# A change to a kernel

A Trainium2 kernel in raw Bass. Each change is traced through the code before it is run; then its result is given, and at the end why.

## The inputs

The reference program's inputs, by name, type and shape:

~~~text
x: float32 [32, 128, 128]
ctx_1024: float32 [32, 77, 128]
L0_attn_Wq: float32 [1024, 128]
L0_attn_Wk: float32 [1024, 128]
L0_attn_Wv: float32 [1024, 128]
L0_attn_Wg: float32 [8, 128]
L0_attn_bg: float32 [8]
L0_attn_Wdl: float32 [96, 128]
L0_attn_Lparam: float32 [8, 12]
L0_attn_Wo: float32 [128, 1024]
L0_attn_ln_g: float32 [128]
L0_attn_ln_b: float32 [128]
L0_xattn_Wq: float32 [128, 128]
L0_xattn_bq: float32 [128]
L0_xattn_Wk: float32 [128, 128]
L0_xattn_bk: float32 [128]
L0_xattn_Wv: float32 [128, 128]
L0_xattn_bv: float32 [128]
L0_xattn_Wo: float32 [128, 128]
L0_xattn_bo: float32 [128]
L0_ffn_norm_weight: float32 [128]
L0_ffn_gate_w: float32 [8, 128]
L0_ffn_w1: float32 [8, 256, 128]
L0_ffn_b1: float32 [8, 256]
L0_ffn_w2: float32 [8, 128, 256]
L0_ffn_b2: float32 [8, 128]
L1_attn_Wqkv: float32 [384, 128]
L1_attn_Wout: float32 [128, 128]
L1_attn_Wpos: float32 [16, 4]
L1_attn_coeffs: float32 [4, 101]
L1_xattn_ln_gamma: float32 [128]
L1_xattn_ln_beta: float32 [128]
L1_xattn_w_q: float32 [128, 1024]
L1_xattn_w_kv: float32 [128, 2048]
L1_xattn_w_out: float32 [1024, 128]
L1_xattn_b_out: float32 [128]
L1_xattn_gate: float32 [1]
L1_ffn_router_w: float32 [16, 128]
L1_ffn_gate_up_proj: float32 [16, 128, 256]
L1_ffn_down_proj: float32 [16, 128, 128]
L1_ffn_shared_gate_w: float32 [512, 128]
L1_ffn_shared_up_w: float32 [512, 128]
L1_ffn_shared_down_w: float32 [128, 512]
~~~

## The kernel

This version passes the check below. Parts that the changes do not touch are left out, as marked.

~~~python
from contextlib import ExitStack
import numpy as np
import concourse.bass as bass
from concourse import mybir
F32 = mybir.dt.float32
BF16 = mybir.dt.bfloat16
U32 = mybir.dt.uint32
ALU = mybir.AluOpType
ACT = mybir.ActivationFunctionType
AX = mybir.AxisListType
P = 128
BATCH = 32
T = 128
D = 128
M = 77
G = 4
GROUPS = BATCH // G
GT = G * T
GM = G * M
# ... lines 20 to 39 left out
class Core:
# ... lines 41 to 45 left out
        self.ident = self.sbuf("ident", [P, P])
# ... lines 47 to 50 left out
        self.bank = ctx.enter_context(nc.psum_tensor("bank", [P, 8, 512], F32))
    def sbuf(self, name, shape, dtype=F32):
        return self.ctx.enter_context(self.nc.sbuf_tensor(name, shape, dtype))
    def semaphore(self, name):
# ... lines 55 to 75 left out
class Moments:
    def __init__(self, core, sbuf, name, eps=LN_EPS):
        self.core, self.nc, self.eps = core, core.nc, eps
        self.stats = sbuf(name + "_stats", [P, G, 6])
        self.moments = sbuf(name + "_moments", [P, G, 2])
        self.variance = sbuf(name + "_variance", [P, G])
        self.rstd = sbuf(name + "_rstd", [P, G])
        self.moments_ready = core.semaphore(name + "_moments_ready")
        self.variance_ready = core.semaphore(name + "_variance_ready")
        self.rstd_ready = core.semaphore(name + "_rstd_ready")
# ... lines 86 to 108 left out
class Norm(Moments):
    def __init__(self, core, sbuf, name):
        super().__init__(core, sbuf, name)
        self.xn = sbuf(name + "_xn", [P, G, D])
        self.xnT = sbuf(name + "_xnT", [P, GT])
        self.xn_ready = core.semaphore(name + "_xn_ready")
        self.flipped = core.semaphore(name + "_flipped")
        self.xnT_ready = core.semaphore(name + "_xnT_ready")
    def source(self, i):
# ... lines 118 to 132 left out
        self.core, self.loads, self.landed, self.count = core, [], {}, {}
    def load(self, stage, name, shape, source, dtype=F32):
        if stage not in self.landed:
            self.landed[stage] = self.core.ctx.enter_context(self.core.nc.semaphore(f"{stage}_weights_landed"))
            self.count[stage] = 0
        tile = self.core.sbuf(name, shape, dtype)
        self.loads.append((stage, tile, source))
        self.count[stage] += 16
        return tile
    def start_loads(self, sp, wanted):
        for stage, tile, source in self.loads:
# ... lines 144 to 147 left out
TB = P // LEVELS
NB = T // TB
# ... lines 150 to 177 left out
def stage1(nc, core, w, scratch):
    with ExitStack() as local:
        core.local = local
        def sbuf(name, shape, dtype=F32):
            return local.enter_context(nc.sbuf_tensor(name, shape, dtype))
# ... lines 183 to 186 left out
        qT = sbuf("s1_qT", [P, G * NB, H1, TB])
# ... lines 188 to 197 left out
        xnT = sbuf("s1_xnT", [P, GT])
# ... lines 199 to 204 left out
        xnT_ready = core.semaphore("s1_xnT_ready")
# ... lines 206 to 210 left out
        exp_ready = core.semaphore("s1_exp_ready")
# ... lines 212 to 227 left out
        x_ready = core.semaphore("s1_x_ready")
# ... lines 229 to 231 left out
        bank = core.bank
        LOGDECAY, LEVEL, SCORE, WORK = 0, 2, 4, 6
        PROJ = H1 + 2 * G
# ... lines 235 to 249 left out
        def keep(copy, k):
            source = bank[:, LOGDECAY + k % 2, :]
# ... lines 252 to 255 left out
        with nc.Block() as block:
# ... lines 257 to 343 left out
            def _(dve):
# ... lines 345 to 367 left out
                def turn(i, more):
# ... lines 369 to 372 left out
                    for n in range(G):
# ... lines 374 to 385 left out
                        for j in range(2):
                            dve.wait_ge(weight_ready, at(i, 2 * G, 2 * n + j + 1))
                            dve.wait_ge(score_done, at(i, 2 * G, 2 * n + j + 1))
                            nc.vector.tensor_tensor(
# ... lines 390 to 392 left out
                                ALU.mult).then_inc(aT_ready, 1)
# ... lines 394 to 406 left out
                    dve.wait_ge(x_ready, at(i, 1, 0))
# ... lines 408 to 417 left out
            def _(pe):
                def small_projections(i):
                    pe.wait_ge(ln.xnT_ready, at(i, 1, 1))
# ... lines 421 to 424 left out
                def project(i, banks):
                    for k in banks:
                        if k < 2:
                            pe.wait_ge(decay_ready, at(i, 2 * G, k - 1))
                        else:
                            pe.wait_ge(kept_by_vector if k % 2 else kept_by_scalar, at(i, PROJ // 2, k // 2))
# ... lines 431 to 457 left out
                def scores_of(i, n):
                    pe.wait_ge(xnT_ready, at(i, 1, 1))
# ... lines 460 to 472 left out
                def turn(i, more):
                    level_of(i, 0)
                    pe.wait_ge(kept_by_scalar, at(i, PROJ // 2, PROJ // 2))
                    pe.wait_ge(kept_by_vector, at(i, PROJ // 2, PROJ // 2))
# ... lines 477 to 499 left out
H = 16
HU = 8
U = G * H // HU
QUADS = 2 * U
SCORE, FLIP, WORK = 0, 4, 6
NORM_FLIP = U - 2
class Softmax:
    def __init__(self, core, sbuf, name, keys, bias=None, shares=False):
        self.core, self.nc, self.keys, self.bias, self.shares = core, core.nc, keys, bias, shares
        self.p = sbuf(name + "_p", [P, 2, HU, keys])
# ... lines 510 to 515 left out
        self.exp_ready = core.semaphore(name + "_exp_ready")
        self.p_flipped = core.semaphore(name + "_p_flipped")
        self.pT_ready = core.semaphore(name + "_pT_ready")
        self.weighed = core.semaphore(name + "_weighed")
# ... lines 520 to 525 left out
    def lower_by_vector(self, dve, i, u):
# ... lines 527 to 531 left out
        scores = self.core.bank[:, first:first + 2, 0:4 * self.keys].rearrange("p g (j m) -> p g j m", m=self.keys)
        dve.wait_ge(self.scored, at(i, U, u + 1))
        dve.wait_ge(self.p_flipped, at(i, QUADS, max(2 * u - 2, 0)))
        if self.bias is None:
# ... lines 536 to 538 left out
            nc.vector.tensor_tensor(p4, scores, peak.rearrange("p (g j) -> p g j", j=4).unsqueeze(3).to_broadcast(
                [P, 2, 4, self.keys]), ALU.subtract).then_inc(self.lowered, 1)
        else:
            h = HU * (u % 2)
            nc.vector.tensor_tensor(p.rearrange("p h m -> p (h m)"), scores.rearrange("p g j m -> p (g j m)"),
                                    self.bias[:, h:h + HU, :].rearrange("p h m -> p (h m)"),
                                    ALU.add).then_inc(self.biased, 1)
# ... lines 546 to 548 left out
            nc.vector.tensor_tensor(p, p, peak.unsqueeze(2).to_broadcast([P, HU, self.keys]),
                                    ALU.subtract).then_inc(self.lowered, 1)
    def banks_read(self):
        return self.lowered if self.bias is None else self.biased
    def exp_by_scalar(self, act, i, u):
        p = self.p[:, u % 2, :, :]
        act.wait_ge(self.lowered, at(i, U, u + 1))
        self.nc.scalar.activation(p, p, ACT.Exp).then_inc(self.exp_ready, 1)
    def share_by_vector(self, dve, i, u):
        nc = self.nc
        p = self.p[:, u % 2, :, :]
        dve.wait_ge(self.exp_ready, at(i, U, u + 1))
        nc.vector.tensor_reduce(self.total[:, u % 2, :], p, AX.X, ALU.add).then_inc(self.total_ready, 1)
# ... lines 562 to 564 left out
        nc.vector.tensor_tensor(p, p, self.inverse[:, u % 2, :].unsqueeze(2).to_broadcast([P, HU, self.keys]),
                                ALU.mult).then_inc(self.share_ready, 1)
    def flip_by_tensor(self, pe, i, u, norm=None):
        nc = self.nc
        pe.wait_ge(self.share_ready if self.shares else self.exp_ready, at(i, U, u + 1))
        for q in (2 * u, 2 * u + 1):
            pe.wait_ge(self.pT_ready, at(i, QUADS, max(q - 1, 0)))
            if norm is not None and q == 2 * NORM_FLIP:
                pe.wait_ge(norm.xnT_ready, at(i + 1, 1, 1))
            for j in range(4):
                last = nc.tensor.transpose(self.core.bank[0:self.keys, FLIP + q % 2, j * T:(j + 1) * T],
                                           self.p[:, u % 2, 4 * (q % 2) + j, :], self.core.ident[:, :])
            last.then_inc(self.p_flipped, 1)
    def pT_by_scalar(self, act, i, u):
        act.wait_ge(self.weighed, at(i, U, max(u - 1, 0)))
        for q in (2 * u, 2 * u + 1):
            h = 4 * (q % 2)
            act.wait_ge(self.p_flipped, at(i, QUADS, q + 1))
            self.nc.scalar.copy(self.pT[0:self.keys, u % 2, h:h + 4, :].rearrange("m h t -> m (h t)"),
                                self.core.bank[0:self.keys, FLIP + q % 2, :]).then_inc(self.pT_ready, 1)
DH = D // H
LANES = 4
LANE = P // LANES
STEP = LANE + DH
def narrow_constants():
    row = np.arange(P)[:, None] % LANE // DH
    return (row == np.arange(LANES)[None, :]).astype(np.float32)
def narrow_weights(w, a, s):
    t = {}
    for name in ("q", "k", "v", "o"):
        t[name] = w.load(s, f"w_{s}_{name}", [P, D], a[f"{s}_w{name}T"])
# ... lines 596 to 602 stand in the diff
def narrow_attention(nc, core, w, s, t, ctxT_dram=None, bias=None):
    cross = ctxT_dram is not None
    keys = M if cross else T
    scale = float(DH) ** -0.5
    with ExitStack() as local:
        core.local = local
        def sbuf(name, shape, dtype=F32):
            return local.enter_context(nc.sbuf_tensor(name, shape, dtype))
        stats = sbuf(s + "_stats", [P, G, 6])
# ... lines 612 to 617 stand in the diff
        qT = sbuf(s + "_qT", [P, GT])
        kT = sbuf(s + "_kT", [P, G, keys])
        own = sbuf(s + "_own", [P, 2, LANES, keys])
        p = sbuf(s + "_p", [P, 2, H, keys])
        peak = sbuf(s + "_peak", [P, 2, H])
        pT = sbuf(s + "_pT", [P, 2, H, T])
        v = sbuf(s + "_v", [P, G, LANES, LANES * STEP])
        ones = sbuf(s + "_ones", [P, LANES * STEP])
# ... lines 626 to 631 stand in the diff
        bq_ready = sem(s + "_bq_ready")
        stats_ready = sem(s + "_stats_ready")
# ... lines 634 to 657 stand in the diff
        out_done = sem(s + "_out_done")
        x_biased = sem(s + "_x_biased")
# ... lines 660 to 668 stand in the diff
                def _(sp):
                    for g in range(GROUPS):
                        if g:
                            sp.wait_ge(v_done, g)
                        sp.dma_start(source[:, :], ctxT_dram[:, g * GM:(g + 1) * GM]).then_inc(ctx_landed, 16)
            @block.gpsimd
# ... lines 675 to 687 stand in the diff
                                            kT[:, b % G, :].unsqueeze(1).to_broadcast([P, LANES, keys]),
                                            t["lane_of"][:, :].unsqueeze(2).to_broadcast([P, LANES, keys]),
                                            ALU.mult).then_inc(own_ready, 1)
                def lower(b):
                    for u in range(2):
                        pool.wait_ge(peak_ready, 2 * b + u + 1)
                        part = p[:, b % 2, HU * u:HU * (u + 1), :]
                        nc.gpsimd.tensor_tensor(
                            part, part, peak[:, b % 2, HU * u:HU * (u + 1)].unsqueeze(2).to_broadcast([P, HU, keys]),
                            ALU.subtract).then_inc(lowered, 1)
# ... lines 698 to 704 stand in the diff
                nc.gpsimd.memset(v[:, :, :, :], 0.0).then_inc(cleared, 1)
                pool.wait_ge(cleared, 2)
                nc.gpsimd.memset(ones[:, :].rearrange("p (j c) -> p j c", c=STEP)[:, :, 0:DH],
# ... lines 708 to 713 stand in the diff
                        own_of(b + 1)
                    if not cross:
                        lower(b)
# ... lines 717 to 769 stand in the diff
                    b, g = step - 1, step // G + 1
                    if b >= 0:
                        exp_of(b, 0)
# ... lines 773 to 788 stand in the diff
                    for n in range(G):
                        last = nc.vector.bn_stats(stats[:, n, :], core.x[:, g * G + n, :])
                    last.then_inc(stats_ready, 1)
                    dve.wait_ge(stats_ready, g + 1)
                    core.hold_vector()
# ... lines 794 to 822 stand in the diff
                        bias[:, HU * u:HU * (u + 1), :].rearrange("p h m -> p (h m)"), ALU.add).then_inc(biased, 1)
                def peak_of(b, u):
                    if cross:
                        part = scores_at(u).rearrange("p g (j m) -> p g j m", m=keys)
                        out = peak[:, b % 2, HU * u:HU * (u + 1)].rearrange("p (g j) -> p g j", j=LANES)
                    else:
                        dve.wait_ge(biased, 2 * b + u + 1)
                        part, out = p[:, b % 2, HU * u:HU * (u + 1), :], peak[:, b % 2, HU * u:HU * (u + 1)]
                        if b >= 2:
                            dve.wait_ge(lowered, 2 * (b - 2) + u + 1)
                    nc.vector.tensor_reduce(out, part, AX.X, ALU.max).then_inc(peak_ready, 1)
# ... lines 834 to 840 stand in the diff
                        peak[:, b % 2, HU * u:HU * (u + 1)].rearrange("p (g j) -> p g j", j=LANES).unsqueeze(
                            3).to_broadcast([P, 2, LANES, keys]), ALU.subtract).then_inc(lowered, 1)
                def soften(b):
                    dve.wait_ge(scored, b + 1)
                    if cross:
                        peak_of(b, 0)
# ... lines 847 to 854 left out
                def head_outputs(b):
                    dve.wait_ge(weighed, b + 1)
                    nc.vector.reciprocal(inverse[:, :], bank[:, SUMS, B:B + T]).then_inc(inverse_ready, 1)
                    dve.wait_ge(inverse_ready, b + 1)
                    if b >= 2:
                        dve.wait_ge(out_done, b - 1)
                    nc.vector.tensor_tensor(oT[:, b % 2, :], bank[:, SUMS, A:A + T], inverse[:, :],
                                            ALU.mult).then_inc(o_ready, 1)
                def add_to_x(b):
                    dve.wait_ge(out_done, b + 1)
# ... lines 865 to 916 stand in the diff
                    for r in range(LANES):
                        rows = slice(LANE * r, LANE * (r + 1))
                        last = nc.tensor.matmul(bank[:, SCORE + r, 0:LANES * keys],
                                                qT[rows, b % G * T:(b % G + 1) * T],
# ... lines 921 to 941 stand in the diff
                            for r in range(LANES):
                                last = nc.tensor.matmul(
                                    bank[LANE * r:LANE * (r + 1), SUMS, at_column:at_column + T], of_lane(r, j),
                                    pT[0:keys, b % 2, LANES * r + j, :], start=(j == 0), stop=(j == LANES - 1),
                                    tile_position=(0, LANE * r))
# ... lines 947 to 977 stand in the diff
    w.s3_norm = w.load("s3", "w_s3_norm", [P, 1], a["s3_norm"].unsqueeze(1))
    w.s3_gateT = w.load("s3", "w_s3_gateT", [P, E3], a["s3_gateT"])
    w.s3_w1T = w.load("s3", "w_s3_w1T", [P, E3 * HID], a["s3_w1T"])
    w.s3_b1 = w.load("s3", "w_s3_b1", [P, E3 * CHUNKS], a["s3_b1T"])
    w.s3_w2T = w.load("s3", "w_s3_w2T", [P, E3 * CHUNKS, D], a["s3_w2T"].rearrange("(c p) d -> p c d", p=P))
    w.s3_b2 = w.load("s3", "w_s3_b2", [E3, D], a["s3_b2"])
    w.s3_count = w.load("s3", "w_s3_count", [P, E3], a["count"][0:E3].unsqueeze(0).to_broadcast([P, E3]))
def stage3(nc, core, w):
    with ExitStack() as local:
        core.local = local
        def sbuf(name, shape, dtype=F32):
            return local.enter_context(nc.sbuf_tensor(name, shape, dtype))
# ... lines 990 to 1004 left out
        sem = core.semaphore
# ... lines 1006 to 1021 left out
        x_ready = sem("s3_x_ready")
        core.start_stage(w.landed["s3"], w.count["s3"])
        bank = core.bank
        MISC, LOGITS, HIDDEN, OUT = 0, 1, 2, 6
        with nc.Block() as block:
            @block.gpsimd
            def _(pool):
# ... lines 1029 to 1031 left out
                def turn(i, more):
# ... lines 1033 to 1037 left out
                    nc.gpsimd.tensor_tensor(x, x, total[:, :, :], ALU.add).then_inc(x_ready, 1)
# ... lines 1039 to 1041 left out
            def _(act):
                def xnT_of(i):
                    act.wait_ge(ln.flipped, at(i, 1, 1))
                    nc.scalar.activation(ln.xnT[:, :], bank[:, MISC, :], ACT.Copy,
                                         scale=w.s3_norm[:, 0:1]).then_inc(ln.xnT_ready, 1)
                def turn(i, more):
                    for e in range(E3):
                        if e == 1:
                            act.wait_ge(gap_ready, at(i, 1, 1))
                            nc.scalar.activation(gap[:, :], gap[:, :], ACT.Tanh, scale=0.5).then_inc(tanh_ready, 1)
                        if e == 2:
                            act.wait_ge(combine_flipped, at(i, 1, 1))
                            nc.scalar.copy(combineT[:, :], bank[0:E3, MISC, :]).then_inc(combineT_ready, 1)
                        act.wait_ge(expert_done, at(i, E3, max(e - 1, 0)))
                        for c in range(CHUNKS):
                            k = e * CHUNKS + c
                            act.wait_ge(hidden_done, at(i, E3 * CHUNKS, k + 1))
                            nc.scalar.activation(hT[:, e % 2, c, :], bank[:, HIDDEN + k % 4, :], ACT.Gelu,
                                                 bias=w.s3_b1[:, k:k + 1]).then_inc(hT_ready, 1)
                    if more:
                        xnT_of(i + 1)
                nc.scalar.preload_act_table_set("gelu_and_others")
                xnT_of(0)
                turns(act, turn)
            @block.vector
            def _(dve):
                def norm(i, chain, part):
                    if part == 1:
                        ln.moments_by_vector(chain, ln.source(i))
                    if part == 2:
                        ln.scaled_by_vector(dve, i, ln.xn, ln.source(i), ln.xn_ready)
                    if part == 3:
                        dve.wait_ge(ln.xn_ready, at(i, G, G))
# ... lines 1075 to 1083 left out
                        nc.vector.tensor_tensor(rms.moments[:, :, 1], rms.moments[:, :, 1], square[:, :],
                                                ALU.add).then_inc(rms.moments_ready, 1)
                    if part == 4:
                        dve.wait_ge(rms.rstd_ready, at(i, 1, 1))
                        for n in range(G):
                            nc.vector.tensor_scalar(tokens[:, n, :], ln.xn[:, n, :], rms.rstd[:, n:n + 1], None,
                                                    ALU.mult).then_inc(tokens_ready, 1)
                def route(i, chain):
# ... lines 1092 to 1098 left out
                    nc.vector.tensor_tensor(gap[:, :], best[:, :, 0], best[:, :, 1], ALU.subtract).then_inc(gap_ready, 1)
# ... lines 1100 to 1113 left out
                    nc.vector.tensor_tensor(combine[:, :, :], combine[:, :, :], second[:, :, :],
                                            ALU.add).then_inc(combine_ready, 1)
                def turn(i, more):
# ... lines 1117 to 1121 left out
                    dve.wait_ge(x_ready, at(i, 1, 0))
                    nc.vector.tensor_tensor(total[:, :, :], bank[:, LOGITS, :].rearrange("p (n d) -> p n d", d=D),
                                            ln.xn[:, :, :], ALU.add).then_inc(total_started, 1)
                    dve.wait_ge(total_started, at(i, 1, 1))
                    for e in range(E3):
# ... lines 1127 to 1129 left out
                        for n in range(G):
                            nc.vector.scalar_tensor_tensor(
                                out=total[:, n, :], in0=bank[:, OUT + e % 2, n * D:(n + 1) * D],
                                scalar=combine[:, n, e:e + 1], in1=total[:, n, :], op0=ALU.mult,
                                op1=ALU.add).then_inc(added, 1)
# ... lines 1135 to 1142 left out
            def _(pe):
# ... lines 1144 to 1149 left out
                def logits_of(i):
                    pe.wait_ge(ln.xnT_ready, at(i, 1, 1))
# ... lines 1152 to 1162 left out
                def output_of(i, e):
                    pe.wait_ge(hT_ready, at(i, E3 * CHUNKS, (e + 1) * CHUNKS))
                    pe.wait_ge(added, at(i, E3 * G, max(e - 1, 0) * G))
                    for n in range(G):
                        for c in range(CHUNKS):
                            last = nc.tensor.matmul(bank[:, OUT + e % 2, n * D:(n + 1) * D],
                                                    hT[:, e % 2, c, n * T:(n + 1) * T],
                                                    w.s3_w2T[:, e * CHUNKS + c, :], start=(c == 0),
                                                    stop=(c == CHUNKS - 1))
                    last.then_inc(expert_done, 1)
# ... lines 1173 to 1206 left out
    before = row[None, :] - np.arange(TAPS)[:, None]
# ... lines 1208 to 1213 left out
    w.bias = w.core.sbuf("pos_bias", [P, H, T])
def make_bias(nc, core, w, bias_dram):
    with ExitStack() as local:
        core.local = local
# ... lines 1218 to 1267 left out
def stage5(nc, core, w, ctxT_dram):
    with ExitStack() as local:
        core.local = local
        def sbuf(name, shape, dtype=F32):
            return local.enter_context(nc.sbuf_tensor(name, shape, dtype))
# ... lines 1273 to 1279 left out
        kT = sbuf("s5_kT", [P, H, GM])
        v = sbuf("s5_v", [P, G, H * D])
        sem = core.semaphore
# ... lines 1283 to 1289 left out
        x_ready = sem("s5_x_ready")
# ... lines 1291 to 1297 left out
        bank = core.bank
        VALUES, OUT = WORK, WORK + 1
# ... lines 1300 to 1328 left out
        with nc.Block() as block:
# ... lines 1330 to 1346 left out
            def _(act):
                def xnT_of(i):
                    act.wait_ge(ln.flipped, at(i, 1, 1))
                    nc.scalar.activation(ln.xnT[:, :], bank[:, FLIP, :], ACT.Identity, bias=w.s5_beta[:, 0:1],
                                         scale=w.s5_gamma[:, 0:1]).then_inc(ln.xnT_ready, 1)
# ... lines 1352 to 1376 left out
            def _(dve):
                def norm(i):
                    chain = Chain(dve, chain_v, i, 2)
                    def part(u):
# ... lines 1381 to 1394 left out
                def add_to_x(i, n):
                    dve.wait_ge(sm.weighed, at(i, U, 2 * n + 2))
                    dve.wait_ge(x_biased, at(i, 1, 1))
                    x = core.x[:, bass.ds(i * G + n, 1), :]
                    nc.vector.tensor_tensor(x, bank[:, OUT, 0:D].unsqueeze(1), x,
                                            ALU.add).then_inc(x_ready, 1)
                def turn(i, more):
                    part = norm(i + 1)
# ... lines 1403 to 1420 left out
            def _(pe):
# ... lines 1422 to 1458 left out
                def weigh(i, u):
                    n = u // 2
                    pe.wait_ge(x_ready, at(i, G, n))
                    pe.wait_ge(sm.pT_ready, at(i, QUADS, 2 * u + 2))
                    pe.wait_ge(values_kept, at(i, G * QUARTERS, (n + 1) * QUARTERS))
                    for j in range(HU):
                        h = HU * (u % 2) + j
                        last = nc.tensor.matmul(bank[:, OUT, 0:D], sm.pT[0:M, u % 2, j, :],
                                                v[0:M, n, h * D:(h + 1) * D], start=(h == 0), stop=(h == H - 1))
                    last.then_inc(sm.weighed, 1)
# ... lines 1469 to 1499 left out
def stage6(nc, core, w, out):
    with ExitStack() as local:
        core.local = local
        def sbuf(name, shape, dtype=F32):
            return local.enter_context(nc.sbuf_tensor(name, shape, dtype))
# ... lines 1505 to 1519 left out
        sem = core.semaphore
# ... lines 1521 to 1539 left out
        x_ready = sem("s6_x_ready")
        out_landed = core.plain_semaphore("s6_out_landed")
        core.start_stage(w.landed["s6"], w.count["s6"])
        bank = core.bank
        MISC, LOGITS, MASK, GATE, UP, SUM, OUT = 0, 1, 2, 4, 5, 6, 7
# ... lines 1545 to 1791 left out
        core = Core(nc, ctx)
# ... lines 1793 to 1841 left out
~~~

## The check

Each version is built for the chip and then run in the instruction-level simulator with its race detector on. The run must end, and the outputs must be finite and agree with the reference within bounds. A version can fail by a data race, a semaphore race, a deadlock, NaN or inf, wrong values, a read of memory that it has not written, or a refusal by the build. The simulator fills memory that was never written with NaN and refuses most reads of bytes that still belong to an earlier tile.

## Change 1, to the kernel above

~~~diff
--- before.py
+++ after.py
@@ -596,7 +596,7 @@
     if s == "s2":
         t["bq"] = w.load(s, f"w_{s}_bq", [P, 1], a[f"{s}_bq"].unsqueeze(1))
         t["bk"] = w.load(s, f"w_{s}_bk", [P, 1], a[f"{s}_bk"].unsqueeze(1))
-        t["bv"] = w.load(s, f"w_{s}_bv", [M, D], a[f"{s}_bv"].unsqueeze(0).to_broadcast([M, D]))
+        t["bv"] = w.load(s, f"w_{s}_bv", [P, 1], a[f"{s}_bv"].unsqueeze(1))
         t["bo"] = w.load(s, f"w_{s}_bo", [P, D], a[f"{s}_bo"].unsqueeze(0).to_broadcast([P, D]))
     t["lane_of"] = w.load(s, f"w_{s}_lane_of", [P, LANES], a["lane_of"])
     return t
@@ -612,6 +612,8 @@
         moments = sbuf(s + "_moments", [P, G, 2])
         variance = sbuf(s + "_variance", [P, G])
         rstd = sbuf(s + "_rstd", [P, G])
+        minus_mean = sbuf(s + "_minus_mean", [P, G])
+        shift = sbuf(s + "_shift", [P, G])
         xn = sbuf(s + "_xn", [P, G, D])
         xnT = sbuf(s + "_xnT", [P, GT])
         source = sbuf(s + "_ctxT", [P, GM]) if cross else xnT
@@ -626,6 +628,8 @@
         inverse = sbuf(s + "_inverse", [P, T])
         oT = sbuf(s + "_oT", [P, 2, T])
         bq_scaled = sbuf(s + "_bq_scaled", [P, 1])
+        bv_wide = sbuf(s + "_bv_spread", [P, D])
+        bo = sbuf(s + "_bo_folded", [P, D])
         sem = core.plain_semaphore
         cleared = sem(s + "_cleared")
         ones_ready = sem(s + "_ones_ready")
@@ -634,24 +638,22 @@
         moments_ready = sem(s + "_moments_ready")
         variance_ready = sem(s + "_variance_ready")
         rstd_ready = sem(s + "_rstd_ready")
+        shift_ready = sem(s + "_shift_ready")
+        minus_mean_ready = sem(s + "_minus_mean_ready")
+        bv_ready = sem(s + "_bv_ready")
+        bias_done = sem(s + "_bias_done")
+        bo_ready = sem(s + "_bo_ready")
         xn_ready = sem(s + "_xn_ready")
-        xn_flipped = sem(s + "_xn_flipped")
-        xnT_ready = sem(s + "_xnT_ready")
         ctx_landed = sem(s + "_ctx_landed")
-        k_done = sem(s + "_k_done")
-        k_kept = sem(s + "_k_kept")
-        q_done = sem(s + "_q_done")
-        q_kept = sem(s + "_q_kept")
         v_done = sem(s + "_v_done")
-        v_kept = sem(s + "_v_kept")
         own_ready = sem(s + "_own_ready")
+        filled = sem(s + "_filled")
+        drained = sem(s + "_drained")
         scored = sem(s + "_scored")
         biased = sem(s + "_biased")
         peak_ready = sem(s + "_peak_ready")
         lowered = sem(s + "_lowered")
         exp_ready = sem(s + "_exp_ready")
-        p_flipped = sem(s + "_p_flipped")
-        pT_ready = sem(s + "_pT_ready")
         weighed = sem(s + "_weighed")
         inverse_ready = sem(s + "_inverse_ready")
         o_ready = sem(s + "_o_ready")
@@ -660,9 +662,30 @@
         x_ready = sem(s + "_x_ready")
         core.start_stage(w.landed[s], w.count[s])
         bank = core.bank
-        SUMS, PROJ = WORK, WORK + 1
-        A, B, OUT = 0, T, 2 * T
+        SUMS, OUT = WORK, WORK + 1
+        A, B = 0, T
         scores_read = lowered if cross else biased
+        place = {}
+        def take(*user):
+            place[user] = len(place)
+        for user in ("xn", "k", "q"):
+            take(user, 0)
+        for step in range(BATCH + 1):
+            g = step // G + 1
+            if step % G == 3 and g < GROUPS:
+                take("k", g)
+            for part in range(2):
+                if step:
+                    take("p", step - 1, 2 * part)
+                    take("p", step - 1, 2 * part + 1)
+                if part == 0 and step % G == 3 and g < GROUPS:
+                    take("q", g)
+                if part == 0 and step % G == 1 and step < BATCH:
+                    take("v", step // G)
+            if step % G == 2 and g < GROUPS:
+                take("xn", g)
+        def flip_bank(*user):
+            return FLIP + place[user] % 2
         with nc.Block() as block:
             if cross:
                 @block.sync
@@ -675,13 +698,18 @@
             def _(pool):
                 def rstd_of(g):
                     pool.wait_ge(moments_ready, g + 1)
+                    nc.gpsimd.tensor_scalar(minus_mean[:, :], moments[:, :, 0], -1.0, 0.0, ALU.mult,
+                                            ALU.add).then_inc(minus_mean_ready, 1)
                     nc.gpsimd.tensor_tensor(variance[:, :], moments[:, :, 1], core.eps[LN_EPS][:, :],
                                             ALU.add).then_inc(variance_ready, 1)
                     pool.wait_ge(variance_ready, g + 1)
                     nc.gpsimd.tensor_tensor(rstd[:, :], variance[:, :], core.minus_half[:, :],
                                             ALU.pow).then_inc(rstd_ready, 1)
+                    pool.wait_ge(minus_mean_ready, g + 1)
+                    pool.wait_ge(rstd_ready, g + 1)
+                    nc.gpsimd.tensor_tensor(shift[:, :], minus_mean[:, :], rstd[:, :], ALU.mult).then_inc(shift_ready, 1)
                 def own_of(b):
-                    pool.wait_ge(k_kept, b // G + 1)
+                    pool.wait_ge(drained, place["k", b // G] + 1)
                     if b >= 2:
                         pool.wait_ge(scored, b - 1)
                     nc.gpsimd.tensor_tensor(own[:, b % 2, :, :],
@@ -698,7 +726,7 @@
                 def bias_x(g):
                     pool.wait_ge(xn_ready, G * (g + 1))
                     x = core.x[:, g * G:(g + 1) * G, :]
-                    nc.gpsimd.tensor_tensor(x, x, t["bo"][:, :].unsqueeze(1).to_broadcast([P, G, D]),
+                    nc.gpsimd.tensor_tensor(x, x, bo[:, :].unsqueeze(1).to_broadcast([P, G, D]),
                                             ALU.add).then_inc(x_biased, 1)
                 rstd_of(0)
                 nc.gpsimd.memset(ones[:, :], 0.0).then_inc(cleared, 1)
@@ -708,6 +736,7 @@
                                  1.0).then_inc(ones_ready, 1)
                 own_of(0)
                 if cross:
+                    pool.wait_ge(bo_ready, 1)
                     bias_x(0)
                 for b in range(BATCH):
                     if b + 1 < BATCH:
@@ -717,53 +746,63 @@
                     g = b // G + 1
                     if g < GROUPS and b % G == 0:
                         rstd_of(g)
-                    if g < GROUPS and b % G == 1 and cross:
+                    if g < GROUPS and b % G == 2 and cross:
                         bias_x(g)
             @block.scalar
             def _(act):
-                def xnT_of(g):
-                    act.wait_ge(xn_flipped, g + 1)
-                    nc.scalar.copy(xnT[:, :], bank[:, PROJ, :]).then_inc(xnT_ready, 1)
+                def xn_of(g):
+                    act.wait_ge(shift_ready, g + 1)
+                    if g:
+                        act.wait_ge(filled, place["xn", g - 1] + 1)
+                    for n in range(G):
+                        nc.scalar.activation(xn[:, n, :], core.x[:, g * G + n, :], ACT.Identity, bias=shift[:, n:n + 1],
+                                             scale=rstd[:, n:n + 1]).then_inc(xn_ready, 1)
+                def keep_xnT(g):
+                    act.wait_ge(filled, place["xn", g] + 1)
+                    nc.scalar.copy(xnT[:, :], bank[:, flip_bank("xn", g), :]).then_inc(drained, 1)
                 def keep_k(g):
-                    act.wait_ge(k_done, g + 1)
+                    act.wait_ge(filled, place["k", g] + 1)
                     if g:
                         act.wait_ge(own_ready, G * g)
-                    out, into = kT[:, :, :].rearrange("p n m -> p (n m)"), bank[:, PROJ, 0:G * keys]
+                    out, into = kT[:, :, :].rearrange("p n m -> p (n m)"), bank[:, flip_bank("k", g), 0:G * keys]
                     if cross:
-                        nc.scalar.activation(out, into, ACT.Identity, bias=t["bk"][:, 0:1]).then_inc(k_kept, 1)
+                        nc.scalar.activation(out, into, ACT.Identity, bias=t["bk"][:, 0:1]).then_inc(drained, 1)
                     else:
-                        nc.scalar.copy(out, into).then_inc(k_kept, 1)
+                        nc.scalar.copy(out, into).then_inc(drained, 1)
                 def keep_q(g):
-                    act.wait_ge(q_done, g + 1)
+                    act.wait_ge(filled, place["q", g] + 1)
                     if g:
                         act.wait_ge(scored, G * g)
+                    q_in = bank[:, flip_bank("q", g), :]
                     if cross:
                         act.wait_ge(bq_ready, 1)
-                        nc.scalar.activation(qT[:, :], bank[:, PROJ, :], ACT.Identity, bias=bq_scaled[:, 0:1],
-                                             scale=scale).then_inc(q_kept, 1)
+                        nc.scalar.activation(qT[:, :], q_in, ACT.Identity, bias=bq_scaled[:, 0:1],
+                                             scale=scale).then_inc(drained, 1)
                     else:
-                        nc.scalar.activation(qT[:, :], bank[:, PROJ, :], ACT.Copy, scale=scale).then_inc(q_kept, 1)
+                        nc.scalar.activation(qT[:, :], q_in, ACT.Copy, scale=scale).then_inc(drained, 1)
                 def keep_v(g):
-                    act.wait_ge(v_done, g + 1)
+                    act.wait_ge(filled, place["v", g] + 1)
                     act.wait_ge(cleared, 2)
                     if g:
                         act.wait_ge(weighed, G * g)
                     nc.scalar.copy(
                         v[0:keys, :, :, :].rearrange("m n g (j c) -> m (n g) j c", c=STEP)[:, :, :, 0:DH],
-                        bank[0:keys, PROJ, :].rearrange("m (x j d) -> m x j d", j=LANES, d=DH)).then_inc(v_kept, 1)
+                        bank[0:keys, flip_bank("v", g), :].rearrange("m (x j d) -> m x j d", j=LANES,
+                                                                     d=DH)).then_inc(drained, 1)
                 def exp_of(b, u):
                     part = p[:, b % 2, HU * u:HU * (u + 1), :]
                     act.wait_ge(lowered, 2 * b + u + 1)
                     nc.scalar.activation(part, part, ACT.Exp).then_inc(exp_ready, 1)
-                def pT_of(b, u):
+                def keep_pT(b, part):
                     if b >= 2:
                         act.wait_ge(weighed, b - 1)
-                    for q in (2 * u, 2 * u + 1):
-                        act.wait_ge(p_flipped, 4 * b + q + 1)
+                    for q in (2 * part, 2 * part + 1):
+                        act.wait_ge(filled, place["p", b, q] + 1)
                         nc.scalar.copy(pT[0:keys, b % 2, 4 * q:4 * q + 4, :].rearrange("m h t -> m (h t)"),
-                                       bank[0:keys, FLIP + q % 2, :]).then_inc(pT_ready, 1)
+                                       bank[0:keys, flip_bank("p", b, q), :]).then_inc(drained, 1)
                 nc.scalar.preload_act_table_set("exp_and_others")
-                xnT_of(0)
+                xn_of(0)
+                keep_xnT(0)
                 keep_k(0)
                 keep_q(0)
                 for step in range(BATCH + 1):
@@ -773,16 +812,19 @@
                     if step % G == 3 and g < GROUPS:
                         keep_k(g)
                     if b >= 0:
-                        exp_of(b, 1)
+                        keep_pT(b, 0)
                     if step % G == 3 and g < GROUPS:
                         keep_q(g)
                     if b >= 0:
-                        pT_of(b, 0)
-                        pT_of(b, 1)
-                    if step % G == 1 and not cross and step < BATCH:
+                        exp_of(b, 1)
+                    if step % G == 1 and step < BATCH:
                         keep_v(step // G)
+                    if b >= 0:
+                        keep_pT(b, 1)
+                    if step % G == 1 and g < GROUPS:
+                        xn_of(g)
                     if step % G == 2 and g < GROUPS:
-                        xnT_of(g)
+                        keep_xnT(g)
             @block.vector
             def _(dve):
                 def moments_of(g):
@@ -794,29 +836,11 @@
                     for n in range(G):
                         last = nc.vector.bn_aggr(moments[:, n, :], stats[:, n, :])
                     last.then_inc(moments_ready, 1)
-                def xn_of(g):
-                    dve.wait_ge(rstd_ready, g + 1)
-                    if g:
-                        dve.wait_ge(xn_flipped, g)
-                    for n in range(G):
-                        nc.vector.tensor_scalar(xn[:, n, :], core.x[:, g * G + n, :], moments[:, n, 0:1],
-                                                rstd[:, n:n + 1], ALU.subtract, ALU.mult).then_inc(xn_ready, 1)
-                def keep_v(g):
-                    dve.wait_ge(v_done, g + 1)
-                    dve.wait_ge(cleared, 2)
-                    if g:
-                        dve.wait_ge(weighed, G * g)
-                    for n in range(G):
-                        last = nc.vector.tensor_tensor(
-                            v[0:keys, n, :, :].rearrange("m g (j c) -> m g j c", c=STEP)[:, :, :, 0:DH],
-                            bank[0:keys, PROJ, n * D:(n + 1) * D].rearrange("m (g j d) -> m g j d", j=LANES, d=DH),
-                            t["bv"][:, :].rearrange("m (g j d) -> m g j d", j=LANES, d=DH), ALU.add)
-                    last.then_inc(v_kept, 1)
                 def scores_at(u):
                     return bank[:, SCORE + 2 * u:SCORE + 2 * u + 2, 0:LANES * keys]
                 def add_bias(b, u):
                     if b >= 2:
-                        dve.wait_ge(p_flipped, 4 * (b - 1))
+                        dve.wait_ge(filled, place["p", b - 2, 3] + 1)
                     nc.vector.tensor_tensor(
                         p[:, b % 2, HU * u:HU * (u + 1), :].rearrange("p h m -> p (h m)"),
                         scores_at(u).rearrange("p g c -> p (g c)"),
@@ -834,7 +858,7 @@
                 def lower(b, u):
                     dve.wait_ge(peak_ready, 2 * b + u + 1)
                     if b >= 2:
-                        dve.wait_ge(p_flipped, 4 * (b - 1))
+                        dve.wait_ge(filled, place["p", b - 2, 3] + 1)
                     nc.vector.tensor_tensor(
                         p[:, b % 2, HU * u:HU * (u + 1), :].rearrange("p (g j) m -> p g j m", j=LANES),
                         scores_at(u).rearrange("p g (j m) -> p g j m", m=keys),
@@ -865,52 +889,59 @@
                     if cross:
                         dve.wait_ge(x_biased, b // G + 1)
                     x = core.x[:, b, :]
-                    nc.vector.tensor_tensor(x, bank[:, SUMS, OUT:OUT + D], x, ALU.add).then_inc(x_ready, 1)
+                    nc.vector.tensor_tensor(x, bank[:, OUT, 0:D], x, ALU.add).then_inc(x_ready, 1)
                 moments_of(0)
-                xn_of(0)
                 if cross:
+                    nc.vector.tensor_copy(bv_wide[:, :], t["bv"][:, 0:1].to_broadcast([P, D])).then_inc(bv_ready, 1)
+                    dve.wait_ge(bias_done, 1)
+                    nc.vector.tensor_tensor(bo[:, :], bank[:, OUT, 0:D], t["bo"][:, :], ALU.add).then_inc(bo_ready, 1)
                     nc.vector.tensor_scalar(bq_scaled[:, :], t["bq"][:, :], scale, None, ALU.mult).then_inc(bq_ready, 1)
-                for step in range(BATCH + 3):
+                for step in range(BATCH + 4):
                     g = step // G + 1
-                    if step >= 3:
-                        add_to_x(step - 3)
                     if step < BATCH:
                         soften(step)
+                    if step >= 4:
+                        add_to_x(step - 4)
                     if 2 <= step < BATCH + 2:
                         head_outputs(step - 2)
-                    if cross and step % G == 1 and step < BATCH:
-                        keep_v(step // G)
                     if step % G == 0 and g < GROUPS:
                         moments_of(g)
-                    if step % G == 1 and g < GROUPS:
-                        xn_of(g)
             @block.tensor
             def _(pe):
+                def fill(*user):
+                    if place[user] >= 2:
+                        pe.wait_ge(drained, place[user] - 1)
+                    return flip_bank(*user)
+                def fold_bias():
+                    pe.wait_ge(bv_ready, 1)
+                    nc.tensor.matmul(bank[:, OUT, 0:D], bv_wide[:, :], t["o"][:, :], start=True,
+                                     stop=True).then_inc(bias_done, 1)
                 def flip_xn(g):
-                    if g:
-                        pe.wait_ge(v_kept, g)
+                    into = fill("xn", g)
                     for n in range(G):
                         pe.wait_ge(xn_ready, G * g + n + 1)
-                        last = nc.tensor.transpose(bank[:, PROJ, n * T:(n + 1) * T], xn[:, n, :], core.ident[:, :])
-                    last.then_inc(xn_flipped, 1)
+                        last = nc.tensor.transpose(bank[:, into, n * T:(n + 1) * T], xn[:, n, :], core.ident[:, :])
+                    last.then_inc(filled, 1)
                 def project_k(g):
-                    pe.wait_ge(xnT_ready, g + 1)
+                    into = fill("k", g)
+                    pe.wait_ge(drained, place["xn", g] + 1)
                     if cross:
                         pe.wait_ge(ctx_landed, (g + 1) * 16)
-                    nc.tensor.matmul(bank[:, PROJ, 0:G * keys], t["k"][:, :], source[:, :], start=True,
-                                     stop=True).then_inc(k_done, 1)
+                    nc.tensor.matmul(bank[:, into, 0:G * keys], t["k"][:, :], source[:, :], start=True,
+                                     stop=True).then_inc(filled, 1)
                 def project_q(g):
-                    pe.wait_ge(k_kept, g + 1)
-                    nc.tensor.matmul(bank[:, PROJ, :], t["q"][:, :], xnT[:, :], start=True,
-                                     stop=True).then_inc(q_done, 1)
+                    into = fill("q", g)
+                    pe.wait_ge(drained, place["xn", g] + 1)
+                    nc.tensor.matmul(bank[:, into, :], t["q"][:, :], xnT[:, :], start=True,
+                                     stop=True).then_inc(filled, 1)
                 def project_v(g):
-                    pe.wait_ge(q_kept, g + 1)
-                    for n in range(G):
-                        last = nc.tensor.matmul(bank[0:keys, PROJ, n * D:(n + 1) * D],
+                    into = fill("v", g)
+                    for n in range(G):
+                        last = nc.tensor.matmul(bank[0:keys, into, n * D:(n + 1) * D],
                                                 source[:, n * keys:(n + 1) * keys], t["v"][:, :], start=True, stop=True)
-                    last.then_inc(v_done, 1)
+                    last.then_inc(filled, 1)
                 def scores_of(b):
-                    pe.wait_ge(q_kept, b // G + 1)
+                    pe.wait_ge(drained, place["q", b // G] + 1)
                     pe.wait_ge(own_ready, b + 1)
                     if b:
                         pe.wait_ge(scores_read, 2 * b)
@@ -921,21 +952,19 @@
                                                 own[rows, b % 2, :, :].rearrange("p j m -> p (j m)"), start=True,
                                                 stop=True, tile_position=(LANE * r, 0))
                     last.then_inc(scored, 1)
-                def flip_p(b, u):
-                    pe.wait_ge(exp_ready, 2 * b + u + 1)
-                    for q in (2 * u, 2 * u + 1):
-                        if 4 * b + q >= 2:
-                            pe.wait_ge(pT_ready, 4 * b + q - 1)
+                def flip_p(b, part):
+                    pe.wait_ge(exp_ready, 2 * b + part + 1)
+                    for q in (2 * part, 2 * part + 1):
+                        into = fill("p", b, q)
                         for j in range(4):
-                            last = nc.tensor.transpose(bank[0:keys, FLIP + q % 2, j * T:(j + 1) * T],
+                            last = nc.tensor.transpose(bank[0:keys, into, j * T:(j + 1) * T],
                                                        p[:, b % 2, 4 * q + j, :], core.ident[:, :])
-                        last.then_inc(p_flipped, 1)
+                        last.then_inc(filled, 1)
                 def weigh(b):
-                    pe.wait_ge(pT_ready, 4 * b + 4)
-                    pe.wait_ge(v_kept, b // G + 1)
+                    pe.wait_ge(drained, max(place["p", b, 3], place["v", b // G]) + 1)
                     pe.wait_ge(ones_ready, 1)
                     if b:
-                        pe.wait_ge(x_ready, b)
+                        pe.wait_ge(o_ready, b)
                     for at_column, of_lane in ((A, lambda r, j: v[0:keys, b % G, r, LANE * j:LANE * (j + 1)]),
                                                (B, lambda r, j: ones[0:keys, LANE * j:LANE * (j + 1)])):
                         for j in range(LANES):
@@ -947,31 +976,37 @@
                     last.then_inc(weighed, 1)
                 def output_of(b):
                     pe.wait_ge(o_ready, b + 1)
-                    nc.tensor.matmul(bank[:, SUMS, OUT:OUT + D], oT[:, b % 2, :], t["o"][:, :], start=True,
+                    if b:
+                        pe.wait_ge(x_ready, b)
+                    elif cross:
+                        pe.wait_ge(bo_ready, 1)
+                    nc.tensor.matmul(bank[:, OUT, 0:D], oT[:, b % 2, :], t["o"][:, :], start=True,
                                      stop=True).then_inc(out_done, 1)
+                if cross:
+                    fold_bias()
                 flip_xn(0)
                 project_k(0)
                 project_q(0)
-                for step in range(BATCH + 2):
+                for step in range(BATCH + 3):
                     g = step // G + 1
                     if step < BATCH:
                         scores_of(step)
                     if step % G == 3 and g < GROUPS:
                         project_k(g)
-                    if step >= 2:
-                        weigh(step - 2)
+                    if 1 <= step <= BATCH:
+                        flip_p(step - 1, 0)
+                    if step >= 3:
+                        output_of(step - 3)
                     if step % G == 3 and g < GROUPS:
                         project_q(g)
+                    if 2 <= step < BATCH + 2:
+                        weigh(step - 2)
                     if step % G == 1 and step < BATCH:
                         project_v(step // G)
                     if 1 <= step <= BATCH:
-                        flip_p(step - 1, 0)
-                    if step >= 2:
-                        output_of(step - 2)
+                        flip_p(step - 1, 1)
                     if step % G == 2 and g < GROUPS:
                         flip_xn(g)
-                    if 1 <= step <= BATCH:
-                        flip_p(step - 1, 1)
 E3, HID = 8, 256
 CHUNKS = HID // P
 def stage3_weights(w, a):
~~~

### Trace

**Step 1. The hunks in order.**
- Weights: `t["bv"]` goes from a broadcast [M, D] to a [P, 1] column.
- Buffers: `minus_mean`, `shift` (both [P, G]), `bv_wide` and `bo` (both [P, D]) are new.
- Semaphores: five are added for shift, minus_mean, bv, bias and bo. `filled` and `drained` are added. `xn_flipped`, `xnT_ready`, `k_done`, `k_kept`, `q_done`, `q_kept`, `v_kept`, `p_flipped` and `pT_ready` go. `v_done` stays as a context line.
- Banks: OUT becomes bank WORK+1 = 7, SUMS stays 6, and all projections and flips alternate over banks 4 and 5 by `place[user] % 2`.
- Pool: `rstd_of` adds minus_mean and shift; `own_of` waits on `drained`; `bias_x` reads `bo` and later groups move to b % G == 2.
- Scalar: `xn_of` and `keep_v` move here, and every drain increments `drained`.
- Vector: `xn_of` and `keep_v` go; the folded bias is built; `add_to_x` lags by 4 and reads bank 7.
- Tensor: `fill` guards each flip bank; every projection and flip increments `filled`; weigh waits on `o_ready`; the output moves to step − 3.

**Step 2. Is the numbering in `place` the order in which PE and ACT issue?** Before the loop it gives xn0=0, k0=1, q0=2. Step 1 gives p(0,0)=3, p(0,1)=4, v0=5, p(0,2)=6, p(0,3)=7. Step 2 gives p(1,0..3)=8..11, xn1=12. Step 3 gives k1=13, p(2,0)=14, p(2,1)=15, q1=16, p(2,2)=17, p(2,3)=18.

PE at step 1 issues `flip_p(0, 0)`, `project_v(0)`, `flip_p(0, 1)`; at step 2 it issues both p parts and then `flip_xn(1)`; at step 3 `project_k(1)`, `flip_p(2, 0)`, `project_q(1)`, `flip_p(2, 1)`. ACT drains in the same sequence, `keep_v(0)` between the two `keep_pT` calls. Last trip: step 32 has only p(31,·), since `step < BATCH` stops v and g = 9 stops the rest. The counts agree.

**Step 3. Can a bank be refilled before it is drained?** `fill` waits `drained >= place - 1`. For v0 at place 5 that is 4, so places 0 to 3 are drained, and place 3 was the previous user of bank 5. For xn1 at 12, it waits for 11, so place 10 is out of bank 4. Each reader waits `filled >= place + 1`. `filled` has PE alone as its incrementer and `drained` ACT alone, so no engine race feeds either count. The bank pair is guarded.

**Step 4. The new normalisation.** `xn_of(g)` on ACT computes x·rstd + shift, with shift = −mean·rstd. Pool waits `minus_mean_ready` and `rstd_ready` at g + 1 before that product. The bias and scale are [P, 1] SBUF operands, a form the Trainium skill's ScalarE page allows. Could Vector overwrite `moments` while Pool reads them? `moments_of(1)` follows `soften(0)`, which waits `scored >= 1`; that needs q0 drained, hence xn0, hence shift_ready 1. Closed by `dve.wait_ge(scored, b + 1)`.

For xn itself, `xn_of(1)` waits `filled >= place["xn", 0] + 1` = 1, so the transposes have read the old xn. Pool's `bias_x(1)` waits `xn_ready` 8, so x is not changed before ACT reads it.

**Step 5. The folded bias.** `bv_wide[k, t]` = bv[k] is copied on Vector; PE waits `bv_ready` and forms sum over k of bv[k]·o[k, d] in bank 7. Softmax shares sum to one, so the bias through the output projection is that constant row. Vector waits `bias_done` before adding `t["bo"]`; only one input is in PSUM. Pool waits `bo_ready` before reading `bo`, and `output_of(0)` waits `bo_ready` before rewriting bank 7. The algebra and the order both hold.

**Step 6. Sums and output.** weigh(1) waits `o_ready >= 1`, which the multiply out of bank 6 increments after both A and B have been read. `output_of(1)` waits `x_ready >= 1`, the read of bank 7. oT slot b % 2 is guarded by `dve.wait_ge(out_done, b - 1)`. Vector runs 36 steps: add_to_x(31) at step 35; PE runs 35: output_of(31) at step 34. No trip is missing.

**Step 7. Overwrites of p, pT, v, xnT.** `lower(2, u)` waits `filled >= place["p", 0, 3] + 1` = 8, so p slot 0 has been transposed. `keep_pT(2, ·)` waits `weighed >= 1`. `keep_v(1)` waits `weighed >= 4`. `keep_xnT(1)` waits `filled >= 13`, past q0 and, in the non-cross use, k0 and v0, the readers of xnT. Each of these has its successor wait.

**Step 8. The removed increments: does every remaining wait still have one?** Removed are increments and waits for the nine deleted names. One name is different: `v_done` survives. Its increment was in `project_v`:
`-        last.then_inc(v_done, 1)`
`+        last.then_inc(filled, 1)`
Its ACT and DVE waits were replaced. The sync block, untouched by any hunk, still reads:
`if g: sp.wait_ge(v_done, g)` and then `sp.dma_start(source[:, :], ctxT_dram[...]).then_inc(ctx_landed, 16)`.
No printed line of the new version increments `v_done`. The only lines left out inside this function, 847 to 854, lie in Vector's `soften`; they are unchanged from a version where PE's `project_v` supplied this count.

**Step 9. Following it in the cross stage.** At g = 0 there is no wait; SP loads the first context and `ctx_landed` reaches 16. `project_k(0)` passes with `(0 + 1) * 16`. At g = 1, SP waits `v_done >= 1` with the value 0 and never issues its second DMA. PE runs steps 0, 1 and 2, including `project_v(0)` and `flip_xn(1)`. At step 3 it issues `scores_of(3)` and then `project_k(1)`: fill needs `drained >= 12`, which arrives, `drained >= 13` arrives with `keep_xnT(1)`, and `pe.wait_ge(ctx_landed, 32)` finds 16.

PE is stopped, so `filled` stays at 13. ACT's `keep_k(1)` waits for 14. Vector and Pool stop soon after. The sync block never reaches its end.

**Step 10. Weighing.** The bank rotation, folded bias and normalisation close on their own waits, and nothing in group 0 shows an earlier race or unwritten read. The non-cross use has no SP load, so it is unaffected. The cross use meets, on every schedule, a wait on a semaphore that nothing increments. The forecast is a deadlock in the second group of the cross-attention stage, starting at `sp.wait_ge(v_done, 1)`.

Verdict before the run: it deadlocks (chance of passing: 3 in 100).

### Result

The version deadlocked.

~~~text
DeadlockException: Deadlock detected!
simulate(): machine quiescent with 13 timeline(s) still parked — deadlock:
  The program has branches, so an instruction said to be still to come may never run.
  Core 0: SP is stuck at I-1406 (DMACopy, kernel.py:696): s2_v_done (Sem161) is 0 and must be >= 1. Nothing found on this core adds to it.
  Core 0: DVE is stuck at I-2258 (Reciprocal, kernel.py:881): s2_weighed (Sem170) is 1 and must be >= 2. PE I-3011 (Matmult, kernel.py:972) would add 1, but comes 46 instructions after I-2959, where PE is stuck; 30 more instructions would add to it.
  Core 0: PL is stuck at I-1457 (EventSemaphore, just before kernel.py:715): s2_drained (Sem164) is 13 and must be >= 14. ACT I-1654 (Activation, kernel.py:769) would add 1, but comes 1 instruction after I-1653, where ACT is stuck; 146 more instructions would add to it.
  Core 0: ACT is stuck at I-1653 (EventSemaphore, just before kernel.py:769): s2_filled (Sem163) is 13 and must be >= 14. PE I-2959 (Matmult, kernel.py:930) would add 1, but PE is stuck 
~~~

## Trying a fix

Steps 8 and 9 found this fault. SP at I-1406 needs s2_v_done >= 1 and finds 0; s2_filled and s2_drained stop at 13, as place["k", 1] predicts. The ACT line is cut. SP needs the moved count, filled through place["v", g - 1].

~~~diff
--- before.py
+++ after.py
@@ -693,5 +693,5 @@
                     for g in range(GROUPS):
                         if g:
-                            sp.wait_ge(v_done, g)
+                            sp.wait_ge(filled, place["v", g - 1] + 1)
                         sp.dma_start(source[:, :], ctxT_dram[:, g * GM:(g + 1) * GM]).then_inc(ctx_landed, 16)
             @block.gpsimd
~~~

For g = 1 SP waits for filled >= 6, reached by project_v(0) before project_k(1) needs the second load. The count also covers project_k(0), so both readers of source have finished. Only PE adds to filled, in the order of place, and later increments follow the counted ones. The new risk is a fault in later groups that the stop hid; a recount of the waits through group 1 and of the last trips finds none. Chance of passing: 91 in 100.

The patched version passed the check.

The run confirms that the second and later context loads now get through; it was not run on a chip. The patch cures the fault: SP again waits for `project_v(g - 1)`, the last reader of `source`, so no overlap and no part of the change is given up. `v_done` stays declared with nothing that uses it in the printed lines. A wait on `drained` at the same place would also close the gap, only later.

## Why change 1 failed

The rule comes from the code and the message: a wait needs an increment that still exists. Before the change, `last.then_inc(v_done, 1)` in `project_v` supplied the SP wait, and it came after both readers of `source`, since PE issues `project_k` of a group first.

A chip would hang too: the Trainium skill's page on debugging hangs names unsatisfiable semaphore waits as a usual cause. Not run on a chip.

The trace in hindsight. The forecast was right. Step 8 decided it, by asking which increments the remaining waits still had, and step 9 followed it to the values in the message. Both hold.

Step 8 leaned on the left-out lines of `soften` being without an increment of `v_done`; the message settles that. The doubts closed in steps 2 to 7, on the bank rotation, the folded bias and the new normalisation, are settled for the simulator by the patched version, which keeps all of them.

To carry over. When a change merges several semaphores into a shared count, list every wait on each old name, including waits in engine blocks that the diff does not touch, and check that each still has an increment.
